# A change to a kernel

A Trainium2 kernel in raw Bass. Each change is traced through the code before it is run; then its result is given, and at the end why.

## The inputs

From the reference program:

~~~python
kernel_name = 'mk_adaln_d1_jaxref_r8_efa4a6'
~~~

The reference program's inputs, by name, type and shape:

~~~text
L0_attn_x: float32 [2, 1024, 256]
L0_attn_g_norm: float32 [256]
L0_attn_Wq: float32 [256, 2048]
L0_attn_Wkv: float32 [256, 256]
L0_attn_Wout: float32 [2048, 256]
L0_attn_g_out: float32 [256]
L0_ffn_router_w: float32 [8, 256]
L0_ffn_w1: float32 [8, 352, 256]
L0_ffn_w2: float32 [8, 256, 176]
L0_c: float32 [2, 256]
L0_wmod: float32 [256, 1536]
~~~

## The kernel

This version passes the check below. Parts that the changes do not touch are left out, as marked.

~~~python
from contextlib import ExitStack
import numpy as np
import concourse.bass as bass
from concourse import mybir
P = 128
BANK = 512
B, N, D = 2, 1024, 256
EPS_LN = 1e-5
EPS_Q = 1e-12 / 256.0
EPS_K = 1e-12
POOL_CONSTANTS = (-0.5, 1.5, EPS_LN, EPS_K, EPS_Q)
KC = D // P
HEADS, DH = 16, 128
PAIRS = HEADS // 2
NT = N // P
CH = N // BANK
STEPS = 2 * NT
ITERS = B * PAIRS
E, TOPK, INNER = 8, 2, 176
ROWS = E * INNER
# ... lines 21 to 26 stand in the diff
F32R = mybir.dt.float32r
U32 = mybir.dt.uint32
ALU = mybir.AluOpType
ACT = mybir.ActivationFunctionType
AX = mybir.AxisListType
HI, LO = 0, 1
PASSES = ((LO, HI), (HI, HI), (HI, LO))
def shape_constants():
    select = np.zeros((P, ROWS), np.float32)
    for k in range(2 * E):
        select[k, (k % E) * INNER:(k % E + 1) * INNER] = 1.0
    not_hi = np.zeros((P, 1), np.float32)
# ... lines 39 to 45 stand in the diff
        def sb(name, shape, dt=F32, where=ctx):
            return where.enter_context(nc.sbuf_tensor(name, shape, dt))
        def sem(name):
            return ctx.enter_context(nc.semaphore(name))
        small = sb("small", [P, SMALL])
        ident = small[:, 0:P]
        experts = small[:, P + 1:SMALL]
# ... lines 53 to 60 left out
        resid = sb("resid", [P, B * NT, D])
        xT = [sb(f"xT{b}", [P, 2, KC, N], F32R) for b in range(B)]
        LNS = 4 * GROUPS
        ln_stats = sb("ln_stats", [P, LNS, GT, 6])
        ln_mv = sb("ln_mv", [P, LNS, GT, 2])
        ln_r = sb("ln_r", [P, LNS, GT])
        ln_nb = sb("ln_nb", [P, LNS, GT])
# ... lines 68 to 74 stand in the diff
        w_hi = sb("w_hi", [P, 2 * PAIRS, KC * D // 2], F32R, where=early)
# ... lines 76 to 129 stand in the diff
        pX = ctx.enter_context(nc.psum_tensor("pX", [P, BANK], F32))
# ... lines 131 to 140 stand in the diff
            "cond_exp cond_den silu_ready mod_ready mod_copied mod_done").split())
        constants_made = sem("constants_made")
        (ln_sem, stats_ready, rstd_chain, rstd_ready, normed, modulated) = map(sem, (
            "ln_sem stats_ready rstd_chain rstd_ready normed modulated").split())
        (whi_ready, wlo_ready) = map(sem, "whi_ready wlo_ready".split())
        (x_job_ready, x_bank_free) = map(sem, "x_job_ready x_bank_free".split())
        (q_copied, q_ss_ready, q_chain, q_rn_ready, qn_ready, t_hi_ready, t_lo_ready) = map(sem, (
            "q_copied q_ss_ready q_chain q_rn_ready qn_ready t_hi_ready t_lo_ready").split())
        (v_hi_ready, v_lo_ready) = map(sem, "v_hi_ready v_lo_ready".split())
        (scores_ready, phi_ready, p32_ready, plo_ready, psum_added, pv_done) = map(sem, (
            "scores_ready phi_ready p32_ready plo_ready psum_added pv_done").split())
# ... lines 152 to 171 stand in the diff
            it, s = it + s // STEPS, s % STEPS
            return 7 * (2 * it + s // NT) + max(s % NT, 1)
        def step(it, s):
            return STEPS * it + s
        def ln_first(g):
            return 2 * g
        def ln_third(g):
            return 2 * GROUPS + 2 * g
        tokens = x.rearrange("b (t p) f -> p (b t) f", p=P)
# ... lines 181 to 189 left out
        def _(sp):
            sp.dma_start(condT[:, :, :], cond).then_inc(dma_c, 16)
            for g in range(GROUPS):
# ... lines 193 to 198 stand in the diff
            sp.dma_start(wkv_raw[:, :, :], wkv.rearrange("(k p) n -> p k n", p=P)).then_inc(dma_wkv, 16)
            sp.dma_start(w_raw[:, :, :], wq.rearrange("(k p) n -> p k n", p=P)).then_inc(dma_wq, 16)
            sp.wait_ge(whi_ready, KC + 2)
            sp.wait_ge(wlo_ready, KC + 2)
# ... lines 203 to 227 left out
            def loads(it, b, first, last):
                if not (first and b == 0):
                    sp.wait_ge(y_bank_free, y_job(2 * it - 1, 4))
                load_wout(2 * it + 1, 1, woutb_in)
                if not (b == B - 1 and last):
                    sp.wait_ge(q_copied, q_job(2 + it + 1, 3))
                    if not isinstance(it, int) or it + 2 < ITERS:
# ... lines 235 to 258 stand in the diff
            sp.wait_ge(dma_out, 16 * GROUPS)
        @block.gpsimd
        def _(pool):
# ... lines 262 to 310 left out
        def _(act):
# ... lines 312 to 323 left out
            def normalise(n, src):
                act.wait_ge(rstd_ready, n + 1)
                for t in range(GT):
                    nc.scalar.activation(z[:, t, :], src[:, t, :], ACT.Identity, scale=ln_r[:, n, t:t + 1],
                                         bias=ln_nb[:, n, t:t + 1]).then_inc(normed, 1)
            def transposed_hi(i, b, c):
# ... lines 330 to 335 stand in the diff
                normalise(ln_first(g), resid[:, GT * g:GT * g + GT, :])
                normalise(ln_first(g) + 1, z)
                transposed_hi(g, g // 2, g % 2)
# ... lines 339 to 360 left out
            def t_hi(dst, bank_job):
                act.wait_ge(x_job_ready, bank_job)
                nc.scalar.copy(dst, pX[:, :]).then_inc(t_hi_ready, 1)
            def chunk(c):
                return slice(c * BANK, (c + 1) * BANK)
# ... lines 366 to 374 left out
            for c in range(CH):
                t_hi(qT[:, 0, HI, chunk(c)], 6 * B + 4 + c + 1)
            def o_hi(head, free):
                act.wait_ge(pv_done, NT * (head + 1))
# ... lines 379 to 384 stand in the diff
                    t = step(it, s)
                    act.wait_ge(scores_ready, t + 1)
                    if not (start and s < 4):
# ... lines 388 to 399 left out
                    if s in A_AT and not end:
                        c = A_AT.index(s)
                        t_hi(qT[:, 0, HI, chunk(c)], x_job(it, 6 + c))
                    if s == 0 and not start:
# ... lines 404 to 443 stand in the diff
            nc.vector.tensor_scalar(cond_e[:, :, :], cond_e[:, :, :], 1.0, None, ALU.add).then_inc(cond_den, 1)
            dve.wait_ge(cond_den, 1)
            nc.vector.reciprocal(cond_e[:, :, :], cond_e[:, :, :]).then_inc(cond_den, 1)
            dve.wait_ge(cond_den, 2)
            nc.vector.tensor_tensor(condT[:, :, :], condT[:, :, :], cond_e[:, :, :], ALU.mult).then_inc(cond_den, 1)
            dve.wait_ge(cond_den, 3)
            nc.vector.tensor_copy(silu_rows[:, :, :, :], condT[:, :, :].unsqueeze(3).broadcast_to([P, KC, B, P])).then_inc(silu_ready, 1)
            def ln(n, src, count=None):
                for t in range(GT):
                    ins = nc.vector.bn_stats(ln_stats[:, n, t, :], src[:, t, :])
                ins.then_inc(ln_sem, 1)
                dve.wait_ge(ln_sem, n + 1)
                for t in range(GT):
                    ins = nc.vector.bn_aggr(ln_mv[:, n, t, :], ln_stats[:, n, t, :])
                ins.then_inc(stats_ready, 1)
            def rows(b, which):
                return mod[:, b, which, :].unsqueeze(1).broadcast_to([P, GT, D])
            def transposed_lo(i, b, c):
                for k in range(KC):
                    dve.wait_ge(xt_hi_ready, KC * i + k + 1)
                    nc.vector.tensor_tensor(xT[b][:, LO, k, c * BANK:(c + 1) * BANK], pS[:, 0, k, :],
                                            xT[b][:, HI, k, c * BANK:(c + 1) * BANK], ALU.subtract).then_inc(xt_lo_ready, 1)
            def modulate(b, half_rows, count, normed_count):
                dve.wait_ge(normed, normed_count)
                nc.vector.tensor_tensor(z[:, :, :], z[:, :, :], rows(b, half_rows + SCALE), ALU.mult).then_inc(modulated, 1)
# ... lines 469 to 474 stand in the diff
                if g == 0:
                    dve.wait_ge(mod_copied, 2 * 3)
                    for h in (0, 3):
                        nc.vector.tensor_scalar(mod[:, :, h + SCALE, :], mod[:, :, h + SCALE, :], 1.0, None, ALU.add).then_inc(mod_done, 1)
# ... lines 479 to 506 left out
            def chunk(c):
                return slice(c * BANK, (c + 1) * BANK)
# ... lines 509 to 518 left out
            def t_lo(hi, dst, count):
                dve.wait_ge(t_hi_ready, count)
                nc.vector.tensor_tensor(dst, pX[:, :], hi, ALU.subtract).then_inc(x_bank_free, 1)
# ... lines 522 to 542 left out
            def add_head(head, k, parity, b, new):
                dve.wait_ge(y_job_ready, y_job(head, k + 1))
                dve.wait_ge(y_bank_free, y_job(head, 0))
                for i in range(2):
# ... lines 547 to 549 left out
                    if new:
                        ins = nc.vector.tensor_scalar(dst, src, rz[:, parity, t:t + 1], None, ALU.mult)
                    else:
# ... lines 553 to 558 stand in the diff
                for s in range(STEPS):
                    t, head, j = step(it, s), 2 * it + s // NT, s % NT
                    dve.wait_ge(p32_ready, t + 1)
# ... lines 562 to 589 left out
                    if s in OA_AT:
                        add_head(2 * it, OA_AT.index(s), 0, b, first)
                    if s == 0 and not start:
# ... lines 593 to 675 stand in the diff
            pe.wait_ge(dma_wmod, 16)
            for c in range(3):
                for b in range(B):
                    i = B * c + b
                    dst = pS[:, i // 2, i % 2, :] if i < 4 else pO[:, i % 2, :]
                    for k in range(KC):
                        mm = pe.matmul(dst, silu_rows[:, k, b, :], wmod_sb[:, k, c * BANK:(c + 1) * BANK], start=(k == 0), stop=(k == KC - 1))
                    mm.then_inc(mod_ready, 1)
            pe.wait_ge(dma_const, 16 * 3)
            def transpose_group(i):
                for k in range(KC):
                    if i:
                        pe.wait_ge(xt_lo_ready, KC * (i - 1) + k + 1)
                    for t in range(GT):
                        mm = pe.transpose(pS[:, 0, k, t * P:(t + 1) * P], z[:, t, k * P:(k + 1) * P], ident)
                    mm.then_inc(xt_ready, 1)
# ... lines 692 to 744 left out
            def sums(head, parity, free):
# ... lines 746 to 748 left out
                for t in range(NT):
                    mm = pe.matmul(pY[:, t:t + 1], psums[:, parity, t * P:(t + 1) * P], ones[:, :], start=True, stop=True)
                mm.then_inc(y_job_ready, 1)
            def project_out(head, k, parity, landed, count):
# ... lines 753 to 756 left out
                for i in range(2):
                    t = 2 * k + i
                    for p, (a, m) in enumerate(PASSES):
                        mm = pe.matmul(pY[:, i * D:(i + 1) * D], oT[:, a, t * P:(t + 1) * P], wout_sb[parity][:, m, :], start=(p == 0), stop=(p == 2))
# ... lines 761 to 766 stand in the diff
                for s in range(STEPS):
                    if not (end and s == STEPS - 1):
                        if not (start and s == 0):
# ... lines 770 to 794 left out
                    if s in OA_AT:
                        project_out(2 * it, OA_AT.index(s), 0, wouta_in, 16 * (it + 1))
                    if s:
# ... lines 798 to 877 stand in the diff
        "wq": np.asarray(inputs["L0_attn_Wq"]),
        "wkv": np.asarray(inputs["L0_attn_Wkv"]),
# ... lines 880 to 888 stand in the diff
    }
    nc = bacc.Bacc("TRN2", target_bir_lowering=False, num_devices=1)
    arrays, args = {}, []
# ... lines 892 to 898 left out
~~~

## The check

Each version is built for the chip and then run in the instruction-level simulator with its race detector on. The run must end, and the outputs must be finite and agree with the reference within bounds. A version can fail by a data race, a semaphore race, a deadlock, NaN or inf, wrong values, a read of memory that it has not written, or a refusal by the build. The simulator fills memory that was never written with NaN and refuses most reads of bytes that still belong to an earlier tile.

## Change 1, to the kernel above

~~~diff
--- before.py
+++ after.py
@@ -21,6 +21,7 @@
 RT = ROWS // P
 GROUPS = B * N // BANK
 GT = BANK // P
+TILE = 2 * KC * P + D
 SMALL = P + 1 + E
 SHIFT, SCALE, GATE = 0, 1, 2
 F32 = mybir.dt.float32
@@ -39,7 +40,7 @@
     not_hi[E:2 * E] = -1.0
     experts = np.tile(np.arange(E, dtype=np.float32), (P, 1))
     return np.concatenate([np.eye(P, dtype=np.float32), not_hi, experts, select], axis=1)
-def adaln_block(nc, x, g_norm, wq, wkv, wout, g_out, router, w_gate, w_up, w_down, cond, wmod,
+def adaln_block(nc, x, g_norm, wq, wkv, wout, g_out, router, experts_w, cond, wmod,
                 consts, out):
     ctx = ExitStack()
     with ctx:
@@ -68,7 +69,23 @@
         ln_t = sb("ln_t", [P, 3, GT])
         pool_c = sb("pool_c", [P, len(POOL_CONSTANTS), GT])
         z = sb("z", [P, GT, D])
-        wkv_raw = sb("wkv_raw", [P, KC, 2 * DH])
+        q_ss = sb("q_ss", [P, 4])
+        q_t = sb("q_t", [P, 3, 4])
+        q_rn = sb("q_rn", [P, 2, 4])
+        rz = sb("rz", [P, 2, NT])
+        router_raw = sb("router_raw", [P, KC, E])
+        router_sb = sb("router_sb", [P, 2, KC, E], F32R)
+        logits = sb("logits", [P, GT, E])
+        top = sb("top", [P, GT, 8])
+        top_at = sb("top_at", [P, GT, 8], U32)
+        top_f = sb("top_f", [P, GT, TOPK])
+        r_d = sb("r_d", [P, GT])
+        r_e = sb("r_e", [P, GT])
+        r_den = sb("r_den", [P, GT])
+        r_w = sb("r_w", [P, GT, TOPK])
+        r_one = sb("r_one", [P, GT, E])
+        r_two = sb("r_two", [P, GT, E])
+        route = sb("route", [P, GT, 2 * E])
         early = ExitStack()
         wmod_sb = sb("wmod_sb", [P, KC, 6 * D], where=early)
         w_raw = sb("w_raw", [P, KC, HEADS * DH], where=early)
@@ -76,54 +93,41 @@
         w_lo = sb("w_lo", [P, 2 * PAIRS, KC * D // 2], F32R, where=early)
         early.close()
         mid = ExitStack()
+        psums = sb("psums", [P, 2, N], where=mid)
+        oT = sb("oT", [P, 2, N], F32R, where=mid)
+        wout_sb = [sb(f"wout_sb{h}", [P, 2, D], F32R, where=mid) for h in range(2)]
         p32 = sb("p32", [P, 4, N], where=mid)
         phi = sb("phi", [P, 4, N], F32R, where=mid)
         plo = sb("plo", [P, 2, N], F32R, where=mid)
-        psums = sb("psums", [P, 2, N], where=mid)
-        oT = sb("oT", [P, 2, N], F32R, where=mid)
-        wout_sb = [sb(f"wout_sb{h}", [P, 2, D], F32R, where=mid) for h in range(2)]
-        kT = [sb(f"kT{b}", [P, 2, N], F32R, where=mid) for b in range(B)]
-        v = [sb(f"v{b}", [P, 2, NT, DH], F32R, where=mid) for b in range(B)]
+        kT1 = sb("kT1", [P, 2, N], F32R, where=mid)
+        v1 = sb("v1", [P, 2, NT, DH], F32R, where=mid)
         qT = sb("qT", [P, 2, 2, N], F32R, where=mid)
         qn = sb("qn", [P, NT, 2, DH], where=mid)
         q_raw = sb("q_raw", [P, 2, 2, 2, DH], where=mid)
         q_sq = sb("q_sq", [P, 2, 2, DH], where=mid)
-        q_ss = sb("q_ss", [P, 4], where=mid)
-        q_t = sb("q_t", [P, 3, 4], where=mid)
-        q_rn = sb("q_rn", [P, 2, 4], where=mid)
-        rz = sb("rz", [P, 2, NT], where=mid)
         wq_sb = sb("wq_sb", [P, 2, KC, D], F32R, where=mid)
+        kT0 = sb("kT0", [P, 2, N], F32R, where=mid)
+        v0 = sb("v0", [P, 2, NT, DH], F32R, where=mid)
         wkv_sb = sb("wkv_sb", [P, 2, KC, D], F32R, where=mid)
+        wkv_raw = sb("wkv_raw", [P, KC, 2 * DH], where=mid)
         mid.close()
+        kT, v = [kT0, kT1], [v0, v1]
         late = ExitStack()
-        gu_w = sb("gu_w", [P, 2, 2, KC, ROWS], F32R, where=late)
-        down_w = sb("down_w", [P, 2, RT, D], F32R, where=late)
-        e_raw = sb("e_raw", [P, KC, ROWS], where=late)
-        down_raw = e_raw[:, :, :].rearrange("p k n -> p (k n)").rearrange("p (r f) -> p r f", f=D)
-        x_again = sb("x_again", [P, GT, D], where=late)
-        logits = sb("logits", [P, GT, E], where=late)
-        top = sb("top", [P, GT, 8], where=late)
-        top_at = sb("top_at", [P, GT, 8], U32, where=late)
-        top_f = sb("top_f", [P, GT, TOPK], where=late)
-        r_d = sb("r_d", [P, GT], where=late)
-        r_e = sb("r_e", [P, GT], where=late)
-        r_den = sb("r_den", [P, GT], where=late)
-        r_w = sb("r_w", [P, GT, TOPK], where=late)
-        r_one = sb("r_one", [P, GT, E], where=late)
-        r_two = sb("r_two", [P, GT, E], where=late)
-        route = sb("route", [P, GT, 2 * E], where=late)
-        rT_hi = sb("rT_hi", [2 * E, BANK], F32R, where=late)
-        rT = sb("rT", [2 * E, B * N], F32R, where=late)
-        select_raw = sb("select_raw", [2 * E, ROWS], where=late)
-        select = sb("select", [2 * E, ROWS], F32R, where=late)
-        router_raw = sb("router_raw", [P, KC, E], where=late)
-        router_sb = sb("router_sb", [P, 2, KC, E], F32R, where=late)
+        sb("still_used", [P, 2 * N + 2 * N + 2 * 2 * D], where=late)
+        expert_w = sb("expert_w", [P, RT, 2, TILE], F32R, where=late)
         act_s = sb("act_s", [P, 2, BANK], where=late)
         act_u = sb("act_u", [P, BANK], where=late)
         act_a = sb("act_a", [P, 2, BANK], where=late)
         act_hi = sb("act_hi", [P, 2, BANK], F32R, where=late)
         act_lo = sb("act_lo", [P, 2, BANK], F32R, where=late)
         o_sb = sb("o_sb", [P, GT, D], where=late)
+        loop_only = 10 * N + 2 * N + 2 * NT * DH + 4 * N + NT * 2 * DH + 8 * DH + 4 * DH + 2 * KC * D
+        sb("up_to_kT0", [P, loop_only - RT * 2 * TILE - 9 * BANK - GT * D], where=late)
+        x_again = sb("x_again", [P, GT, D], where=late)
+        rT = sb("rT", [2 * E, 2, BANK], F32R, where=late)
+        rT_hi = sb("rT_hi", [2 * E, BANK], F32R, where=late)
+        select = sb("select", [2 * E, ROWS], F32R, where=late)
+        e_raw = sb("e_raw", [P, 2, TILE], where=late)
         late.close()
         pS = ctx.enter_context(nc.psum_tensor("pS", [P, 2, CH, BANK], F32))
         pO = ctx.enter_context(nc.psum_tensor("pO", [P, CH, BANK], F32))
@@ -131,10 +135,11 @@
         pY = ctx.enter_context(nc.psum_tensor("pY", [P, BANK], F32))
         wq_split = nc.dram_tensor("wq_split", [ITERS, P, 2, KC * D], F32, kind="Internal").ap()
         wout_split = nc.dram_tensor("wout_split", [2 * ITERS, P, 2, D], F32, kind="Internal").ap()
+        select_dram = nc.dram_tensor("select_dram", [2 * E, ROWS], F32, kind="Internal").ap()
         (dma_c, dma_const, dma_wmod, dma_wq, dma_wkv, dma_wout, dma_scratch, dma_out,
-         wq_in, wouta_in, woutb_in, dma_w1, dma_w2, dma_w3, dma_moe) = map(sem, (
+         wq_in, wouta_in, woutb_in, dma_router, dma_select, select_in, e_raw_in) = map(sem, (
              "dma_c dma_const dma_wmod dma_wq dma_wkv dma_wout dma_scratch dma_out "
-             "wq_in wouta_in woutb_in dma_w1 dma_w2 dma_w3 dma_moe").split())
+             "wq_in wouta_in woutb_in dma_router dma_select select_in e_raw_in").split())
         dma_x = [sem(f"dma_x{g}") for g in range(GROUPS)]
         x_again_in = sem("x_again_in")
         (cond_exp, cond_den, silu_ready, mod_ready, mod_copied, mod_done) = map(sem, (
@@ -152,20 +157,20 @@
         (o_hi_ready, o_lo_ready, y_job_ready, y_bank_free) = map(sem, (
             "o_hi_ready o_lo_ready y_job_ready y_bank_free").split())
         (xt_ready, xt_hi_ready, xt_lo_ready) = map(sem, "xt_ready xt_hi_ready xt_lo_ready".split())
-        (logits_ready, logits_copied, top_ready, route_chain, exp_ready, route_ready, rT_psum,
-         rT_hi_ready, rT_ready) = map(sem, (
-             "logits_ready logits_copied top_ready route_chain exp_ready route_ready rT_psum "
-             "rT_hi_ready rT_ready").split())
-        (gu_ready, cw_ready, silu_done, u_done, a_done, ahi_done, alo_done, down_done, o_mul,
-         o_done, ehi_ready, elo_ready, misc_ready) = map(sem, (
-             "gu_ready cw_ready silu_done u_done a_done ahi_done alo_done down_done o_mul "
-             "o_done ehi_ready elo_ready misc_ready").split())
+        (top_ready, route_chain, exp_ready, route_ready, rT_hi_ready) = map(sem, (
+            "top_ready route_chain exp_ready route_ready rT_hi_ready").split())
+        (router_hi, router_lo, gu_ready, cw_ready, silu_done, u_done, a_done, ahi_done, alo_done, down_done, o_mul,
+         o_done, ehi_ready, elo_ready) = map(sem, (
+             "router_hi router_lo gu_ready cw_ready silu_done u_done a_done ahi_done alo_done down_done o_mul "
+             "o_done ehi_ready elo_ready").split())
         def q_job(n, k):
             return 4 * n + k + 1
         def t_job(n, k):
             return 2 * B + 4 * n + k + 1
         def x_job(it, k):
             return 6 * B + 6 + 8 * it + k + 1
+        def between_job(g, k):
+            return x_job(ITERS - 1, 2 + 4 * g + k)
         def y_job(head, k):
             return 5 * head + k + 1
         def added(it, s):
@@ -193,6 +198,8 @@
                 sp.dma_start(resid[:, GT * g:GT * g + GT, :], tokens[:, GT * g:GT * g + GT, :]).then_inc(dma_x[g], 16)
                 if g == 0:
                     sp.dma_start(wmod_sb[:, :, :], wmod.rearrange("(k p) n -> p k n", p=P)).then_inc(dma_wmod, 16)
+            sp.dma_start(router_raw[:, :, :], router.rearrange("(k p) e -> p k e", p=P)).then_inc(dma_router, 16)
+            sp.dma_start(select_dram, consts[0:2 * E, SMALL:SMALL + ROWS]).then_inc(dma_select, 16)
             sp.dma_start(small[:, :], consts[:, 0:SMALL]).then_inc(dma_const, 16)
             sp.dma_start(gnorm[:, :], g_norm).then_inc(dma_const, 16)
             sp.dma_start(gout[:, :], g_out.rearrange("(a f) -> a f", a=1).broadcast_to([P, D])).then_inc(dma_const, 16)
@@ -235,24 +242,32 @@
                         load_wq(it + 2)
                     sp.wait_ge(y_bank_free, y_job(2 * it, 4))
                     load_wout(2 * it + 2, 0, wouta_in)
+            def load_x_again(g):
+                if g:
+                    sp.wait_ge(modulated, 2 * GROUPS + 4 * g - 2)
+                sp.dma_start(x_again[:, :, :], tokens[:, GT * g:GT * g + GT, :]).then_inc(x_again_in, 16)
+            def load_expert(t):
+                sp.dma_start(e_raw[:, t % 2, :], experts_w[t, :, :]).then_inc(e_raw_in, 16)
             for b in range(B):
                 loads(PAIRS * b, b, True, False)
                 with sp.Fori(PAIRS * b + 1, PAIRS * b + PAIRS - 2) as it:
                     loads(it, b, False, False)
                 loads(PAIRS * b + PAIRS - 2, b, False, False)
+                if b == B - 1:
+                    sp.wait_ge(y_bank_free, y_job(2 * (ITERS - 1) - 2, 4))
+                    load_x_again(0)
+                    sp.wait_ge(dma_select, 16)
+                    sp.dma_start(select[:, :].bitcast(F32), select_dram).then_inc(select_in, 16)
+                    for t in range(2):
+                        load_expert(t)
                 loads(PAIRS * b + PAIRS - 1, b, False, True)
-            sp.wait_ge(y_bank_free, y_job(2 * ITERS - 1, 4))
-            sp.dma_start(router_raw[:, :, :], router.rearrange("(k p) e -> p k e", p=P)).then_inc(dma_moe, 16)
-            sp.dma_start(select_raw[:, :], consts[0:2 * E, SMALL:SMALL + ROWS]).then_inc(dma_moe, 16)
-            sp.dma_start(x_again[:, :, :], tokens[:, 0:GT, :]).then_inc(x_again_in, 16)
-            sp.dma_start(e_raw[:, :, :], w_gate.rearrange("(k p) n -> p k n", p=P)).then_inc(dma_w1, 16)
-            sp.wait_ge(elo_ready, 1)
-            sp.dma_start(e_raw[:, :, :], w_up.rearrange("(k p) n -> p k n", p=P)).then_inc(dma_w2, 16)
-            sp.wait_ge(elo_ready, 2)
-            sp.dma_start(down_raw, w_down.rearrange("(r p) f -> p r f", p=P)).then_inc(dma_w3, 16)
-            for g in range(1, GROUPS):
-                sp.wait_ge(modulated, 2 * GROUPS + 4 * g - 2)
-                sp.dma_start(x_again[:, :, :], tokens[:, GT * g:GT * g + GT, :]).then_inc(x_again_in, 16)
+            for t in range(2, RT):
+                sp.wait_ge(elo_ready, t - 1)
+                load_expert(t)
+                if t == 4:
+                    load_x_again(1)
+            for g in range(2, GROUPS):
+                load_x_again(g)
             for g in range(GROUPS):
                 sp.wait_ge(o_done, g + 1)
                 sp.dma_start(out_tokens[:, GT * g:GT * g + GT, :], o_sb[:, :, :]).then_inc(dma_out, 16)
@@ -330,6 +345,8 @@
                 for k in range(KC):
                     act.wait_ge(xt_ready, KC * i + k + 1)
                     nc.scalar.copy(xT[b][:, HI, k, c * BANK:(c + 1) * BANK], pS[:, 0, k, :]).then_inc(xt_hi_ready, 1)
+            act.wait_ge(dma_router, 16)
+            nc.scalar.copy(router_sb[:, HI, :, :], router_raw[:, :, :]).then_inc(router_hi, 1)
             for g in range(GROUPS):
                 if g:
                     act.wait_ge(xt_ready, KC * g)
@@ -379,6 +396,29 @@
                 if free:
                     act.wait_ge(y_job_ready, y_job(head - 1, 4))
                 nc.scalar.copy(oT[:, HI, :].rearrange("p (c n) -> p c n", c=CH), pO[:, :, :]).then_inc(o_hi_ready, 1)
+            def between(slot):
+                for g in range(GROUPS):
+                    stage = slot - BETWEEN[g]
+                    if stage == NORMALISE_1:
+                        if g:
+                            act.wait_ge(x_job_ready, between_job(g - 1, 1))
+                        normalise(ln_third(g), resid[:, GT * g:GT * g + GT, :])
+                    if stage == NORMALISE_2:
+                        normalise(ln_third(g) + 1, resid[:, GT * g:GT * g + GT, :])
+                    if stage in TRANSPOSE_AT:
+                        k, c = TRANSPOSE_AT.index(stage), g % 2
+                        t_hi(xT[g // 2][:, HI, k, chunk(c)], between_job(g, k))
+                    if stage == ROUTE_EXP:
+                        act.wait_ge(top_ready, g + 1)
+                        nc.scalar.activation(r_e[:, :], r_d[:, :], ACT.Exp).then_inc(exp_ready, 1)
+                    if stage == ROUTE_T:
+                        act.wait_ge(x_job_ready, between_job(g, 3))
+                        if g:
+                            act.wait_ge(x_bank_free, between_job(g - 1, 3))
+                        nc.scalar.copy(rT_hi[:, :], pX[0:2 * E, :]).then_inc(rT_hi_ready, 1)
+            def split_hi(t):
+                act.wait_ge(e_raw_in, 16 * (t + 1))
+                nc.scalar.copy(expert_w[:, t, HI, :], e_raw[:, t % 2, :]).then_inc(ehi_ready, 1)
             def steps(it, b, first, last):
                 start, end = b == 0 and first, b == B - 1 and last
                 for s in range(STEPS):
@@ -404,40 +444,26 @@
                         o_hi(2 * it - 1, True)
                     if s == NT:
                         o_hi(2 * it, not start)
+                    if end:
+                        between(s)
             act.wait_ge(dma_scratch, 16 * 8)
             iterations(act, steps)
             o_hi(2 * ITERS - 1, True)
-            act.wait_ge(y_bank_free, y_job(2 * ITERS - 1, 4))
-            act.wait_ge(dma_moe, 32)
-            nc.scalar.copy(select[:, :], select_raw[:, :]).then_inc(misc_ready, 1)
-            nc.scalar.copy(router_sb[:, HI, :, :], router_raw[:, :, :]).then_inc(misc_ready, 1)
-            for i, landed in enumerate((dma_w1, dma_w2, dma_w3)):
-                act.wait_ge(landed, 16)
-                nc.scalar.copy(gu_w[:, i, HI, :, :] if i < 2 else down_w[:, HI, :, :], e_raw[:, :, :] if i < 2 else down_raw).then_inc(ehi_ready, 1)
-            for g in range(GROUPS):
-                if g:
-                    act.wait_ge(xt_ready, KC * (GROUPS + g))
-                normalise(ln_third(g), resid[:, GT * g:GT * g + GT, :])
-                act.wait_ge(modulated, 2 * GROUPS + 4 * g + 2)
-                normalise(ln_third(g) + 1, resid[:, GT * g:GT * g + GT, :])
-                transposed_hi(GROUPS + g, g // 2, g % 2)
-                act.wait_ge(top_ready, g + 1)
-                nc.scalar.activation(r_e[:, :], r_d[:, :], ACT.Exp).then_inc(exp_ready, 1)
-                act.wait_ge(rT_psum, g + 1)
-                if g:
-                    act.wait_ge(rT_ready, g)
-                nc.scalar.copy(rT_hi[:, :], pX[0:2 * E, :]).then_inc(rT_hi_ready, 1)
-            for g in range(GROUPS):
-                for t in range(RT):
-                    n = RT * g + t
-                    act.wait_ge(gu_ready, n + 1)
-                    if before(g, t) > 0:
-                        act.wait_ge(u_done, before(g, t))
-                    nc.scalar.activation(act_s[:, t % 2, :], pS[:, t % 2, 0, :], ACT.Silu).then_inc(silu_done, 1)
-                    act.wait_ge(a_done, n + 1)
-                    if before(g, t) > 0:
-                        act.wait_ge(down_done, before(g, t))
-                    nc.scalar.copy(act_hi[:, t % 2, :], act_a[:, t % 2, :]).then_inc(ahi_done, 1)
+            act.wait_ge(psum_added, 7 * 2 * ITERS)
+            for t in range(AHEAD):
+                split_hi(t)
+            for n in range(GROUPS * RT):
+                act.wait_ge(gu_ready, n + 1)
+                if n >= 2:
+                    act.wait_ge(u_done, n - 1)
+                nc.scalar.activation(act_s[:, n % 2, :], pS[:, n % 2, 0, :], ACT.Silu).then_inc(silu_done, 1)
+                act.wait_ge(a_done, n + 1)
+                if n >= 2:
+                    act.wait_ge(down_done, n - 1)
+                nc.scalar.copy(act_hi[:, n % 2, :], act_a[:, n % 2, :]).then_inc(ahi_done, 1)
+                if n + AHEAD < RT:
+                    split_hi(n + AHEAD)
+                between(STEPS + n)
         @block.vector
         def _(dve):
             dve.wait_ge(cond_exp, 1)
@@ -469,6 +495,8 @@
                 dve.wait_ge(modulated, count)
                 nc.vector.tensor_tensor(z[:, :, :], z[:, :, :], rows(b, half_rows + SHIFT), ALU.add).then_inc(modulated, 1)
                 dve.wait_ge(modulated, count + 1)
+            dve.wait_ge(router_hi, 1)
+            nc.vector.tensor_tensor(router_sb[:, LO, :, :], router_raw[:, :, :], router_sb[:, HI, :, :], ALU.subtract).then_inc(router_lo, 1)
             for g in range(GROUPS):
                 dve.wait_ge(dma_x[g], 16)
                 ln(ln_first(g), resid[:, GT * g:GT * g + GT, :])
@@ -553,6 +581,66 @@
                         ins = nc.vector.scalar_tensor_tensor(out=dst, in0=src, scalar=rz[:, parity, t:t + 1], in1=dst,
                                                              op0=ALU.mult, op1=ALU.add)
                 ins.then_inc(y_bank_free, 1)
+            chain = [0]
+            def link(ins):
+                chain[0] += 1
+                ins.then_inc(route_chain, 1)
+                dve.wait_ge(route_chain, chain[0])
+            def between(slot):
+                for g in range(GROUPS):
+                    stage = slot - BETWEEN[g]
+                    b, m = g // 2, 2 * GROUPS + 4 * g
+                    here = resid[:, GT * g:GT * g + GT, :]
+                    if stage == STATS_1:
+                        dve.wait_ge(y_bank_free, y_job(HEADS * (b + 1) - 1, 4))
+                        ln(ln_third(g), here)
+                    if stage == GATE_ADD:
+                        dve.wait_ge(normed, 2 * GT * GROUPS + 2 * GT * g + GT)
+                        nc.vector.tensor_tensor(z[:, :, :], z[:, :, :], rows(b, GATE), ALU.mult).then_inc(modulated, 1)
+                        dve.wait_ge(modulated, m + 1)
+                        dve.wait_ge(x_again_in, 16 * (g + 1))
+                        nc.vector.tensor_tensor(here, z[:, :, :], x_again[:, :, :], ALU.add).then_inc(modulated, 1)
+                        dve.wait_ge(modulated, m + 2)
+                        ln(ln_third(g) + 1, here)
+                    if stage == MODULATE:
+                        modulate(b, 3, m + 3, 2 * GT * GROUPS + 2 * GT * g + 2 * GT)
+                    if stage in TRANSPOSE_AT:
+                        k, c = TRANSPOSE_AT.index(stage), g % 2
+                        t_lo(xT[b][:, HI, k, chunk(c)], xT[b][:, LO, k, chunk(c)], t_job(ITERS, KC * g + k))
+                    if stage == LOGITS:
+                        dve.wait_ge(x_job_ready, between_job(g, 2))
+                        nc.vector.tensor_copy(logits[:, :, :], pX[:, 0:GT * E].rearrange("p (t e) -> p t e", e=E)).then_inc(x_bank_free, 1)
+                        dve.wait_ge(x_bank_free, between_job(g, 2))
+                        for t in range(GT):
+                            ins = nc.vector.max(top[:, t, :], logits[:, t, :])
+                        link(ins)
+                        for t in range(GT):
+                            ins = nc.vector.max_index(top_at[:, t, :], top[:, t, :], logits[:, t, :])
+                        link(ins)
+                        link(nc.vector.tensor_copy(top_f[:, :, :], top_at[:, :, 0:TOPK]))
+                        nc.vector.tensor_tensor(r_d[:, :], top[:, :, 1], top[:, :, 0], ALU.subtract).then_inc(top_ready, 1)
+                    if stage == ROUTE_EXP:
+                        dve.wait_ge(exp_ready, g + 1)
+                        link(nc.vector.tensor_scalar(r_den[:, :], r_e[:, :], 1.0, None, ALU.add))
+                        link(nc.vector.reciprocal(r_w[:, :, 0], r_den[:, :]))
+                        link(nc.vector.tensor_tensor(r_w[:, :, 1], r_w[:, :, 0], r_e[:, :], ALU.mult))
+                        for t in range(GT):
+                            nc.vector.tensor_scalar(r_one[:, t, :], experts, top_f[:, t, 0:1], r_w[:, t, 0:1], ALU.is_equal, ALU.mult)
+                            ins = nc.vector.tensor_scalar(r_two[:, t, :], experts, top_f[:, t, 1:2], r_w[:, t, 1:2], ALU.is_equal, ALU.mult)
+                        link(ins)
+                        if g:
+                            dve.wait_ge(x_job_ready, between_job(g - 1, 3))
+                        nc.vector.tensor_tensor(route[:, :, 0:E], r_one[:, :, :], r_two[:, :, :], ALU.add)
+                        nc.vector.tensor_tensor(route[:, :, E:2 * E], r_one[:, :, :], r_two[:, :, :], ALU.add).then_inc(route_ready, 1)
+                    if stage == ROUTE_T:
+                        dve.wait_ge(rT_hi_ready, g + 1)
+                        if g >= 2:
+                            dve.wait_ge(cw_ready, RT * (g - 1))
+                        nc.vector.scalar_tensor_tensor(out=rT[:, g % 2, :], in0=rT_hi[:, :], scalar=small[0:2 * E, P:P + 1],
+                                                       in1=pX[0:2 * E, :], op0=ALU.mult, op1=ALU.add).then_inc(x_bank_free, 1)
+            def split_lo(t):
+                dve.wait_ge(ehi_ready, t + 1)
+                nc.vector.tensor_tensor(expert_w[:, t, LO, :], e_raw[:, t % 2, :], expert_w[:, t, HI, :], ALU.subtract).then_inc(elo_ready, 1)
             def steps(it, b, first, last):
                 start, end = b == 0 and first, b == B - 1 and last
                 before_b = b - 1 if first else b
@@ -593,83 +681,44 @@
                         o_lo(2 * it - 1)
                     if s == NT:
                         o_lo(2 * it)
+                    if end:
+                        between(s)
             dve.wait_ge(dma_scratch, 16 * 8)
             iterations(dve, steps)
             o_lo(2 * ITERS - 1)
+            split_lo(0)
             row_sums(2 * ITERS - 1, 1)
             for k in range(4):
                 add_head(2 * ITERS - 1, k, 1, B - 1, False)
-            dve.wait_ge(misc_ready, 2)
-            nc.vector.tensor_tensor(router_sb[:, LO, :, :], router_raw[:, :, :], router_sb[:, HI, :, :], ALU.subtract).then_inc(misc_ready, 1)
-            for i in range(3):
-                dve.wait_ge(ehi_ready, i + 1)
-                raw = e_raw[:, :, :] if i < 2 else down_raw
-                hi, lo = [gu_w[:, i, s, :, :] if i < 2 else down_w[:, s, :, :] for s in (HI, LO)]
-                nc.vector.tensor_tensor(lo, raw, hi, ALU.subtract).then_inc(elo_ready, 1)
-            dve.wait_ge(y_bank_free, y_job(2 * ITERS - 1, 4))
-            chain = [0]
-            def link(ins):
-                chain[0] += 1
-                ins.then_inc(route_chain, 1)
-                dve.wait_ge(route_chain, chain[0])
-            for g in range(GROUPS):
-                b, m = g // 2, 2 * GROUPS + 4 * g
-                here = resid[:, GT * g:GT * g + GT, :]
-                ln(ln_third(g), here)
-                dve.wait_ge(normed, 2 * GT * GROUPS + 2 * GT * g + GT)
-                nc.vector.tensor_tensor(z[:, :, :], z[:, :, :], rows(b, GATE), ALU.mult).then_inc(modulated, 1)
-                dve.wait_ge(modulated, m + 1)
-                dve.wait_ge(x_again_in, 16 * (g + 1))
-                nc.vector.tensor_tensor(here, z[:, :, :], x_again[:, :, :], ALU.add).then_inc(modulated, 1)
-                dve.wait_ge(modulated, m + 2)
-                ln(ln_third(g) + 1, here)
-                modulate(b, 3, m + 3, 2 * GT * GROUPS + 2 * GT * g + 2 * GT)
-                transposed_lo(GROUPS + g, b, g % 2)
-                dve.wait_ge(logits_ready, g + 1)
-                link(nc.vector.tensor_copy(logits[:, :, :], pY[:, 0:GT * E].rearrange("p (t e) -> p t e", e=E)))
-                for t in range(GT):
-                    ins = nc.vector.max(top[:, t, :], logits[:, t, :])
-                link(ins)
-                for t in range(GT):
-                    ins = nc.vector.max_index(top_at[:, t, :], top[:, t, :], logits[:, t, :])
-                link(ins)
-                link(nc.vector.tensor_copy(top_f[:, :, :], top_at[:, :, 0:TOPK]))
-                nc.vector.tensor_tensor(r_d[:, :], top[:, :, 1], top[:, :, 0], ALU.subtract).then_inc(top_ready, 1)
-                dve.wait_ge(exp_ready, g + 1)
-                link(nc.vector.tensor_scalar(r_den[:, :], r_e[:, :], 1.0, None, ALU.add))
-                link(nc.vector.reciprocal(r_w[:, :, 0], r_den[:, :]))
-                link(nc.vector.tensor_tensor(r_w[:, :, 1], r_w[:, :, 0], r_e[:, :], ALU.mult))
-                for t in range(GT):
-                    nc.vector.tensor_scalar(r_one[:, t, :], experts, top_f[:, t, 0:1], r_w[:, t, 0:1], ALU.is_equal, ALU.mult)
-                    ins = nc.vector.tensor_scalar(r_two[:, t, :], experts, top_f[:, t, 1:2], r_w[:, t, 1:2], ALU.is_equal, ALU.mult)
-                link(ins)
-                if g:
-                    dve.wait_ge(rT_psum, g)
-                nc.vector.tensor_tensor(route[:, :, 0:E], r_one[:, :, :], r_two[:, :, :], ALU.add)
-                nc.vector.tensor_tensor(route[:, :, E:2 * E], r_one[:, :, :], r_two[:, :, :], ALU.add).then_inc(route_ready, 1)
-                dve.wait_ge(rT_hi_ready, g + 1)
-                nc.vector.scalar_tensor_tensor(out=rT[:, g * BANK:(g + 1) * BANK], in0=rT_hi[:, :], scalar=small[0:2 * E, P:P + 1],
-                                               in1=pX[0:2 * E, :], op0=ALU.mult, op1=ALU.add).then_inc(rT_ready, 1)
-            for g in range(GROUPS):
-                for t in range(RT):
-                    n = RT * g + t
-                    dve.wait_ge(silu_done, n + 1)
-                    if n:
-                        dve.wait_ge(a_done, n)
-                    nc.vector.tensor_tensor(act_u[:, :], act_s[:, t % 2, :], pS[:, t % 2, 1, :], ALU.mult).then_inc(u_done, 1)
-                    dve.wait_ge(u_done, n + 1)
-                    dve.wait_ge(cw_ready, n + 1)
-                    if before(g, t) > 0:
-                        dve.wait_ge(ahi_done, before(g, t))
-                    nc.vector.tensor_tensor(act_a[:, t % 2, :], act_u[:, :], pX[:, :], ALU.mult).then_inc(a_done, 1)
-                    dve.wait_ge(ahi_done, n + 1)
-                    nc.vector.tensor_tensor(act_lo[:, t % 2, :], act_a[:, t % 2, :], act_hi[:, t % 2, :], ALU.subtract).then_inc(alo_done, 1)
+                if k == 1:
+                    split_lo(1)
+            for t in range(2, AHEAD):
+                split_lo(t)
+            def output(g):
                 dve.wait_ge(down_done, RT * (g + 1))
                 if g:
                     dve.wait_ge(dma_out, 16 * g)
                 nc.vector.tensor_tensor(o_sb[:, :, :], pO[:, :, :].rearrange("p c (t f) -> p (c t) f", f=D), rows(g // 2, 3 + GATE), ALU.mult).then_inc(o_mul, 1)
                 dve.wait_ge(o_mul, g + 1)
                 nc.vector.tensor_tensor(o_sb[:, :, :], o_sb[:, :, :], resid[:, GT * g:GT * g + GT, :], ALU.add).then_inc(o_done, 1)
+            for n in range(GROUPS * RT):
+                dve.wait_ge(silu_done, n + 1)
+                if n:
+                    dve.wait_ge(a_done, n)
+                nc.vector.tensor_tensor(act_u[:, :], act_s[:, n % 2, :], pS[:, n % 2, 1, :], ALU.mult).then_inc(u_done, 1)
+                dve.wait_ge(u_done, n + 1)
+                dve.wait_ge(cw_ready, n + 1)
+                if n >= 2:
+                    dve.wait_ge(ahi_done, n - 1)
+                nc.vector.tensor_tensor(act_a[:, n % 2, :], act_u[:, :], pY[:, :], ALU.mult).then_inc(a_done, 1)
+                if n and n % RT == 0:
+                    output(n // RT - 1)
+                if n + AHEAD < RT:
+                    split_lo(n + AHEAD)
+                dve.wait_ge(ahi_done, n + 1)
+                nc.vector.tensor_tensor(act_lo[:, n % 2, :], act_a[:, n % 2, :], act_hi[:, n % 2, :], ALU.subtract).then_inc(alo_done, 1)
+                between(STEPS + n)
+            output(GROUPS - 1)
         @block.tensor
         def _(pe):
             pe.wait_ge(silu_ready, 1)
@@ -761,6 +810,69 @@
                 mm.then_inc(y_job_ready, 1)
             pe.wait_ge(x_bank_free, 6 * B + 6)
             scores(0, 0)
+            def between(slot):
+                for g in range(GROUPS):
+                    stage = slot - BETWEEN[g]
+                    if stage in TRANSPOSE_AT:
+                        k = TRANSPOSE_AT.index(stage)
+                        pe.wait_ge(modulated, 2 * GROUPS + 4 * g + 4)
+                        pe.wait_ge(x_bank_free, between_job(g, k) - 1)
+                        for t in range(GT):
+                            mm = pe.transpose(pX[:, t * P:(t + 1) * P], z[:, t, k * P:(k + 1) * P], ident)
+                        mm.then_inc(x_job_ready, 1)
+                    if stage == LOGITS:
+                        pe.wait_ge(x_bank_free, between_job(g, 1))
+                        pe.wait_ge(router_lo, 1)
+                        for t in range(GT):
+                            at = (g % 2) * BANK + t * P
+                            for p, (a, m) in enumerate(PASSES):
+                                for c in range(KC):
+                                    mm = pe.matmul(pX[:, t * E:(t + 1) * E], xT[g // 2][:, a, c, at:at + P], router_sb[:, m, c, :],
+                                                   start=(p == 0 and c == 0), stop=(p == 2 and c == KC - 1))
+                        mm.then_inc(x_job_ready, 1)
+                    if stage == ROUTE_T:
+                        pe.wait_ge(route_ready, g + 1)
+                        pe.wait_ge(x_bank_free, between_job(g, 2))
+                        for t in range(GT):
+                            mm = pe.transpose(pX[0:2 * E, t * P:(t + 1) * P], route[:, t, :], ident)
+                        mm.then_inc(x_job_ready, 1)
+            def up(n):
+                g, t = n // RT, n % RT
+                if n >= 2:
+                    pe.wait_ge(u_done, n - 1)
+                if g == 0:
+                    pe.wait_ge(elo_ready, t + 1)
+                if t == 0:
+                    pe.wait_ge(x_bank_free, between_job(g, 1))
+                for u in range(2):
+                    for p, (a, m) in enumerate(PASSES):
+                        for c in range(KC):
+                            at = (KC * u + c) * P
+                            mm = pe.matmul(pS[:, n % 2, u, :], expert_w[:, t, a, at:at + P],
+                                           xT[g // 2][:, m, c, (g % 2) * BANK:(g % 2 + 1) * BANK],
+                                           start=(p == 0 and c == 0), stop=(p == 2 and c == KC - 1))
+                mm.then_inc(gu_ready, 1)
+            def routing(n):
+                g, t = n // RT, n % RT
+                if t == 0:
+                    pe.wait_ge(x_bank_free, between_job(g, 3))
+                if n:
+                    pe.wait_ge(a_done, n)
+                else:
+                    pe.wait_ge(select_in, 16)
+                    pe.wait_ge(y_bank_free, y_job(2 * ITERS - 1, 4))
+                pe.matmul(pY[:, :], select[:, t * P:(t + 1) * P], rT[:, g % 2, :], start=True, stop=True).then_inc(cw_ready, 1)
+            def down(n):
+                g, t = n // RT, n % RT
+                pe.wait_ge(alo_done, n + 1)
+                if t == 0 and g:
+                    pe.wait_ge(o_mul, g)
+                for i in range(GT):
+                    for p, (a, m) in enumerate(PASSES):
+                        w = (act_hi, act_lo)[a][:, n % 2, i * P:(i + 1) * P]
+                        mm = pe.matmul(pO[:, i // 2, (i % 2) * D:(i % 2 + 1) * D], w, expert_w[:, t, m, 2 * KC * P:TILE],
+                                       start=(t == 0 and p == 0 and i % 2 == 0), stop=(t == RT - 1 and p == 2), skip_group_check=True)
+                mm.then_inc(down_done, 1)
             def steps(it, b, first, last):
                 start, end = b == 0 and first, b == B - 1 and last
                 q_batch = b + 1 if last else b
@@ -798,80 +910,44 @@
                         weighted_values(it, b, s - 1, start and s == 1)
                     elif not start:
                         weighted_values(it - 1, b - 1 if first else b, STEPS - 1, False)
+                    if end:
+                        between(s)
             iterations(pe, steps)
             weighted_values(ITERS - 1, B - 1, STEPS - 1, False)
             sums(2 * ITERS - 1, 1, True)
             for k in range(4):
                 project_out(2 * ITERS - 1, k, 1, woutb_in, 16 * ITERS)
-            pe.wait_ge(misc_ready, 3)
-            for g in range(GROUPS):
-                pe.wait_ge(modulated, 2 * GROUPS + 4 * g + 4)
-                if g == 0:
+                if k == 1:
                     pe.wait_ge(p32_ready, STEPS * ITERS)
-                transpose_group(GROUPS + g)
-                pe.wait_ge(xt_lo_ready, KC * (GROUPS + g + 1))
-                pe.wait_ge(y_bank_free, y_job(2 * ITERS - 1, 4))
-                if g:
-                    pe.wait_ge(top_ready, g)
-                for t in range(GT):
-                    at = (g % 2) * BANK + t * P
-                    for p, (a, m) in enumerate(PASSES):
-                        for c in range(KC):
-                            mm = pe.matmul(pY[:, t * E:(t + 1) * E], xT[g // 2][:, a, c, at:at + P], router_sb[:, m, c, :],
-                                           start=(p == 0 and c == 0), stop=(p == 2 and c == KC - 1))
-                mm.then_inc(logits_ready, 1)
-                pe.wait_ge(route_ready, g + 1)
-                if g:
-                    pe.wait_ge(rT_ready, g)
-                for t in range(GT):
-                    mm = pe.transpose(pX[0:2 * E, t * P:(t + 1) * P], route[:, t, :], ident)
-                mm.then_inc(rT_psum, 1)
-            pe.wait_ge(elo_ready, 3)
-            pe.wait_ge(rT_ready, GROUPS)
-            def up(g, t):
-                n = RT * g + t
-                if before(g, t) > 0:
-                    pe.wait_ge(u_done, before(g, t))
-                for u in range(2):
-                    for p, (a, m) in enumerate(PASSES):
-                        for c in range(KC):
-                            mm = pe.matmul(pS[:, t % 2, u, :], gu_w[:, u, a, c, t * P:(t + 1) * P],
-                                           xT[g // 2][:, m, c, (g % 2) * BANK:(g % 2 + 1) * BANK],
-                                           start=(p == 0 and c == 0), stop=(p == 2 and c == KC - 1))
-                mm.then_inc(gu_ready, 1)
-                if n:
-                    pe.wait_ge(a_done, n)
-                pe.matmul(pX[:, :], select[:, t * P:(t + 1) * P], rT[:, g * BANK:(g + 1) * BANK], start=True, stop=True).then_inc(cw_ready, 1)
-            def down(g, t):
-                pe.wait_ge(alo_done, RT * g + t + 1)
-                if t == 0 and g:
-                    pe.wait_ge(o_mul, g)
-                for i in range(GT):
-                    for p, (a, m) in enumerate(PASSES):
-                        w = (act_hi, act_lo)[a][:, t % 2, i * P:(i + 1) * P]
-                        mm = pe.matmul(pO[:, i // 2, (i % 2) * D:(i % 2 + 1) * D], w, down_w[:, m, t, :],
-                                       start=(t == 0 and p == 0 and i % 2 == 0), stop=(t == RT - 1 and p == 2), skip_group_check=True)
-                mm.then_inc(down_done, 1)
-            up(0, 0)
-            for g in range(GROUPS):
-                for t in range(RT):
-                    if t + 1 < RT:
-                        up(g, t + 1)
-                    elif g + 1 < GROUPS:
-                        up(g + 1, 0)
-                    down(g, t)
+                    up(0)
+            routing(0)
+            up(1)
+            for n in range(GROUPS * RT):
+                if n + 1 < GROUPS * RT:
+                    routing(n + 1)
+                if n + 2 < GROUPS * RT:
+                    up(n + 2)
+                down(n)
+                between(STEPS + n)
 B_AT = [0, 2]
 Q_AT = [3, 5, 7, 9]
 A_AT = [12, 13]
 Z_B, Z_A = 1, 10
 OB_AT = [2, 3, 4, 6]
 OA_AT = [11, 12, 13, 14]
-def before(g, t):
-    return RT * g + t - 1 if t >= 2 else RT * g - t
+STATS_1, NORMALISE_1, GATE_ADD, NORMALISE_2, MODULATE = range(5)
+TRANSPOSE_AT = (5, 6)
+LOGITS, ROUTE_EXP, ROUTE_T = 7, 8, 9
+BETWEEN = (1, 13, 20, 32)
+AHEAD = 3
+def row_tiles(w1, w2):
+    def stationary(w):
+        return w.reshape(RT, P, KC, P).transpose(0, 3, 2, 1).reshape(RT, P, KC * P)
+    down = w2.transpose(0, 2, 1).reshape(RT, P, D)
+    return np.concatenate([stationary(w1[:, :INNER]), stationary(w1[:, INNER:]), down], axis=2)
 def kernel(**inputs):
     import concourse.bacc as bacc
     from concourse.bass_utils import run_bass_kernel_spmd
-    w1 = np.asarray(inputs["L0_ffn_w1"])
     laid_out = {
         "x": np.asarray(inputs["L0_attn_x"]),
         "g_norm": np.asarray(inputs["L0_attn_g_norm"]).reshape(KC, P).T,
@@ -880,9 +956,7 @@
         "wout": np.asarray(inputs["L0_attn_Wout"]),
         "g_out": np.asarray(inputs["L0_attn_g_out"]),
         "router": np.asarray(inputs["L0_ffn_router_w"]).T,
-        "w_gate": w1[:, :INNER].reshape(ROWS, D).T,
-        "w_up": w1[:, INNER:].reshape(ROWS, D).T,
-        "w_down": np.asarray(inputs["L0_ffn_w2"]).transpose(0, 2, 1).reshape(ROWS, D),
+        "experts_w": row_tiles(np.asarray(inputs["L0_ffn_w1"]), np.asarray(inputs["L0_ffn_w2"])),
         "cond": np.asarray(inputs["L0_c"]).T.reshape(KC, P, B).transpose(1, 0, 2),
         "wmod": np.asarray(inputs["L0_wmod"]),
         "consts": shape_constants(),
~~~

### Trace

1. The hunks, in order.
 - `TILE` = 2·2·128+256 = 768. `experts_w` replaces three weight arguments.
 - Routing and q-norm tiles become permanent. `wkv_raw` moves into `mid`, which is reordered. `late` is laid out again with `expert_w`, a two-slot `e_raw`, and x_again/rT/rT_hi/select placed over kT0 onwards.
 - New semaphores include router_hi/lo, select_in, e_raw_in and dma_select. `between_job` is added.
 - SP: `load_x_again`, `load_expert`, early loads before the last iteration.
 - ACT, DVE, PE: `between(slot)` runs inside the last iteration and the expert loop. The expert loop is flattened to n = 0..43. Routing matmuls move to pY, and logits and route transposes go to pX.
 - Host: `row_tiles` and `BETWEEN = (1, 13, 20, 32)`, `AHEAD = 3`.

2. SBUF layout, in 4-byte words. Do `late` tiles land on live `mid` tiles? psums 2048 + oT 2048 + wout_sb 1024 = 5120, which equals `still_used`. `loop_only` = 10240+2048+2048+4096+2048+1024+512+1024 = 23040, so kT0 begins at 28160. In `late`, expert_w 16896 + act tiles 4608 + o_sb 1024 = 22528, so the pad is 512 and x_again also begins at 28160. From there: x_again 1024, rT 1024, rT_hi 512, select 1408, e_raw 1536, ending at 33664. `mid` ends at 28160+2048+2048+1024+512 = 33792. The early-loaded tiles cover only kT0, v0, wkv_sb and wkv_raw.

3. Space. The `early` set is 3072+4096+4096+4096 = 15360 words, and kT1 begins at exactly 5120+10240 = 15360. The permanent tiles come to about 18484 words, part of them inferred from use because lines 53 to 60 are left out, plus about 340 for the moved small tiles. With 33792 that is about 52616 words, or 210464 bytes, against about 208 KiB. Growth over the old layout is only about 1200 bytes. Nothing printed points at a refusal.

4. Is the early load over kT0/v0 ordered? SP first executes `sp.wait_ge(y_bank_free, y_job(2 * (ITERS - 1) - 2, 4))`, which is y_job(28, 4) = 145. Head 28 belongs to batch 1, and its output follows every batch-0 score and weighted value on PE, whose matmuls complete in program order according to the Trainium skill's TensorE page. This overlap closes.

5. pX job numbers. x_job(15, 0) = 18+120+1 = 139. The last iteration uses only the two `B_AT` jobs, 139 and 140. between_job(0, 0) = x_job(15, 2) = 141, and PE waits x_bank_free ≥ 140 for it. Group 0 transposes at slots 6 and 7, after B_AT's 0 and 2. Logits are job 143 and the route transpose 144. Group 1 takes 145 to 148 at slots 18, 19, 20, 22. Group 2's transposes come at 25 and 26. Order holds. For t_hi_ready, t_job(16, 0) = 4+64+1 = 69, one above the 68 of the attention part.

6. Does the unchanged Pool block supply rstd during the last iteration? ACT at slot 2 waits `rstd_ready` ≥ 9. The Pool lines are left out. DVE's `steps` computes `head` and `j` next to the p32_ready wait, which suggests that the psum additions are on DVE and Pool is free by then. The printed lines cannot settle it, so nothing rests on it.

7. Group 0 on DVE, last iteration. Slot 1 is STATS_1, waiting y_job(15, 4) = 80, long met. Slot 3 is GATE_ADD: normed ≥ 32+4 = 36, then `dve.wait_ge(x_again_in, 16 * (g + 1))` = 16. `load_x_again(0)` was issued before `loads(15, ...)`, so this passes. The modulated semaphore reaches 10 here, and 12 at slot 5. The second `normalise` lost its direct `modulated` wait. However, its statistics are issued after `dve.wait_ge(modulated, m + 2)`, and the rstd wait follows those.

8. Group 1 on DVE. `stage = slot - BETWEEN[g]` with BETWEEN[1] = 13, and `STATS_1, NORMALISE_1, GATE_ADD, NORMALISE_2, MODULATE = range(5)`. STATS_1 is slot 13, NORMALISE_1 slot 14, GATE_ADD slot 15. STEPS = 2·8 = 16, so slot 15 is s = 15, still inside `steps` under `if end: between(s)`. There DVE waits x_again_in ≥ 32. Which instruction brings it from 16 to 32?

9. The second x_again_in increment is `load_x_again(1)`, called only under `if t == 4:` in SP's `for t in range(2, RT)`. SP reaches t = 4 after three waits, `sp.wait_ge(elo_ready, t - 1)`, with values 1, 2 and 3. `load_x_again(1)` itself needs modulated ≥ 8+4−2 = 10, which step 7 supplies.

10. Who increments elo_ready? Only `split_lo` on DVE. Its first call is `split_lo(0)`, printed after `iterations(dve, steps)` and `o_lo(2 * ITERS - 1)`. `split_lo(1)` comes inside the last `add_head` loop, and `split_lo(2)` in `for t in range(2, AHEAD)`. The left-out lines of DVE's `steps` are unchanged and cannot call the new function. So elo_ready is 0 while DVE is in slot 15.

11. The cycle: DVE at slot 15 waits x_again_in ≥ 32. SP stands at t = 2, waiting elo_ready ≥ 1, which comes from an instruction later on DVE's own queue. x_again_in remains 16 for ever. No timing avoids this, because both waits are in program order on their queues. ACT's `split_hi(0)` cannot help, since elo_ready is not its semaphore.

12. Would another path issue that load? `for g in range(2, GROUPS)` starts at 2 and stands after the blocked loop. The early block calls only `load_x_again(0)`, `load_expert(0)` and `load_expert(1)`. Neither closes the suspicion.

13. Remaining places, briefly. e_raw slot reuse is sound: the load of t waits for split_lo(t−2). The loop's `up(n+2)` waits u_done ≥ n+1, which DVE gives before needing down(n). pY for routing waits y_job(31, 4) and then a_done ≥ n. rT slot reuse waits cw_ready ≥ 11·(g−1). Each rT slot is also read only after x_bank_free reaches between_job(g, 3). `row_tiles` gives columns (u, c, row), then down, matching `(KC * u + c) * P` and `2 * KC * P:TILE`.

14. Weighing. Layout, job numbers and reuse waits close. The Pool question of step 6 is open, but its bad outcome would also be a hang. The x_again cycle of steps 8 to 11 is certain on every schedule that reaches it, and it comes before the expert loop. The forecast is a deadlock in the last attention iteration, at DVE's group-1 GATE_ADD.

Verdict before the run: it deadlocks (chance of passing: 3 in 100).

### Result

The version failed with a semaphore race.

~~~text
SemaphoreRace: Activation (I-2359) waits for semaphore $114 e_raw_in >= 16, which can be met by SP (I-213) (incremented it to 16) and also by SP (I-214) (incremented it to 32): on hardware the wait may pass after either.
~~~

## Trying a fix

`split_hi(0)` on Activation (I-2359) waits e_raw_in >= 16. SP calls `load_expert(0)` and `load_expert(1)` back to back (I-213 and I-214 by that order), each adding 16 to $114, so the simulator sees 16, then 32. Nothing orders their completions; increments from load 1 can satisfy the wait for load 0. The added `load_expert` set this off, and later tiles repeat it. The repair counts each `e_raw` slot separately: tile t needs 16 * (t // 2 + 1). Tile t + 2 is loaded only after `split_lo(t)`, hence after that wait. Serialising both loads would cost the two-slot overlap. Steps 8 to 11 also hold: `load_x_again(1)` must leave the elo_ready loop, after `loads(15, ...)`; its modulated >= 10 wait protects `x_again`.

~~~diff
--- before.py
+++ after.py
@@ -138,7 +138,8 @@
         select_dram = nc.dram_tensor("select_dram", [2 * E, ROWS], F32, kind="Internal").ap()
         (dma_c, dma_const, dma_wmod, dma_wq, dma_wkv, dma_wout, dma_scratch, dma_out,
-         wq_in, wouta_in, woutb_in, dma_router, dma_select, select_in, e_raw_in) = map(sem, (
+         wq_in, wouta_in, woutb_in, dma_router, dma_select, select_in) = map(sem, (
              "dma_c dma_const dma_wmod dma_wq dma_wkv dma_wout dma_scratch dma_out "
-             "wq_in wouta_in woutb_in dma_router dma_select select_in e_raw_in").split())
+             "wq_in wouta_in woutb_in dma_router dma_select select_in").split())
+        e_raw_in = [sem(f"e_raw_in{i}") for i in range(2)]
         dma_x = [sem(f"dma_x{g}") for g in range(GROUPS)]
         x_again_in = sem("x_again_in")
@@ -248,5 +249,5 @@
                 sp.dma_start(x_again[:, :, :], tokens[:, GT * g:GT * g + GT, :]).then_inc(x_again_in, 16)
             def load_expert(t):
-                sp.dma_start(e_raw[:, t % 2, :], experts_w[t, :, :]).then_inc(e_raw_in, 16)
+                sp.dma_start(e_raw[:, t % 2, :], experts_w[t, :, :]).then_inc(e_raw_in[t % 2], 16)
             for b in range(B):
                 loads(PAIRS * b, b, True, False)
@@ -262,9 +263,8 @@
                         load_expert(t)
                 loads(PAIRS * b + PAIRS - 1, b, False, True)
+            load_x_again(1)
             for t in range(2, RT):
                 sp.wait_ge(elo_ready, t - 1)
                 load_expert(t)
-                if t == 4:
-                    load_x_again(1)
             for g in range(2, GROUPS):
                 load_x_again(g)
@@ -418,5 +418,5 @@
                         nc.scalar.copy(rT_hi[:, :], pX[0:2 * E, :]).then_inc(rT_hi_ready, 1)
             def split_hi(t):
-                act.wait_ge(e_raw_in, 16 * (t + 1))
+                act.wait_ge(e_raw_in[t % 2], 16 * (t // 2 + 1))
                 nc.scalar.copy(expert_w[:, t, HI, :], e_raw[:, t % 2, :]).then_inc(ehi_ready, 1)
             def steps(it, b, first, last):
~~~

Each slot semaphore has one load in flight, and the next increment follows the wait through ehi_ready and elo_ready. SP now reaches `load_x_again(1)` without needing elo_ready; modulated reaches 10 at DVE slot 3, before the wait at slot 15. One more semaphore is used and no SBUF. The main risk is a second hidden fault: the left-out Pool lines may not supply rstd in time, or a reused tile may lack an ordering. Chance of passing: 72 in 100.

The patched version passed the check.

The run confirms that the patched version passes the check; it was not run on a chip. The patch cures the race and keeps two loads in flight, at the price of one more semaphore. The move of `load_x_again(1)` was not tested alone. It gives up no overlap that the code shows, since elo_ready ≥ 1 comes later on DVE's queue than the modulated increment to 10.

## Why change 1 failed

Among DMA loads that each add 16 to one semaphore, an increment that a wait did not count is safe only if it is ordered after the wait or after the increments that the wait counted. The second load's were ordered after neither. By the Trainium skill's DMA page, engines finish independently, so `split_hi(0)` could copy stale `e_raw[:, 0, :]`. A chip can be harmed; no chip run shows it. Before the change, `dma_w1`, `dma_w2` and `dma_w3` each served one load.

The trace in hindsight. Step 13 stopped short, with a statement that is true only of reuse: "e_raw slot reuse is sound: the load of t waits for split_lo(t−2)". That protects the slot's bytes from being overwritten. It does not show which load satisfies ACT's wait, and no step counted `e_raw_in`.

Step 11 dismissed `split_hi(0)` as unable to help the cycle and did not examine its own wait. Step 14 let a certain deadlock exclude an earlier report. DVE stalls at the end of slot 15, while `split_hi(0)` comes on ACT before `between(16)`; ACT can likely still reach it, though whether the detector needs that is not shown.

The cycle of steps 8 to 11 stands in the printed code, but no run reported it. The patched version lacks it: `load_x_again(1)` comes before the first `elo_ready` wait.

To carry over. When a change streams DMA loads through several slots, count the loads that can be in flight on each semaphore, and check that an intermediate wait value can only mean the intended load. Slot reuse being ordered does not answer this, and finding a deadlock does not end the check.
